# A change to a kernel

A Trainium2 kernel in raw Bass. Each change is traced through the code before it is run; then its result is given, and at the end why.

## The inputs

The reference program's inputs, by name, type and shape:

~~~text
L0_attn_x: float32 [8, 256, 128]
L0_attn_Wqkv: float32 [128, 384]
L0_attn_bqkv: float32 [384]
L0_attn_Wout: float32 [128, 128]
L0_attn_bout: float32 [128]
L0_ffn_gate_w: float32 [128, 16]
L0_ffn_gate_b: float32 [16]
L0_ffn_shared_wg: float32 [128, 64]
L0_ffn_shared_wu: float32 [128, 64]
L0_ffn_shared_wd: float32 [64, 128]
L0_ffn_experts_wg: float32 [16, 128, 64]
L0_ffn_experts_wu: float32 [16, 128, 64]
L0_ffn_experts_wd: float32 [16, 64, 128]
~~~

## The kernel

This version passes the check below. Parts that the changes do not touch are left out, as marked.

~~~python
import numpy as np
import concourse.bass as bass
from concourse import mybir
from contextlib import ExitStack
B, T, C, H, D = 8, 256, 128, 16, 8
E, I, TOPK = 16, 64, 2
P = 128
GB = 2
G = B // GB
GT = GB * T
NTB = GT // P
SB = T // P
NQ = 4
QB = H // NQ
NBLK = B * QB
LEAD = 4
NCH = E // 2 + 1
NCHUNKS = G * NCH
PRODUCTS = ((0, 0), (1, 0), (2, 0), (0, 1), (1, 1), (0, 2))
RUNS = (((0, 3, 0), (3, 2, 0), (5, 1, 0)), ((0, 3, 0), (3, 2, 1), (5, 1, 2)))
WRITES = sum(len(runs) for runs in RUNS)
TERMS = len(PRODUCTS)
PARTS = 3
KROWS = TERMS * D
MROW = 2 * KROWS
MROWS = 2 * PARTS
KALL = MROW + MROWS
SCALE = float(D) ** -0.5
EPS = 1e-5
CHLEAD = 6
ROUTE_STAGES = 7
SPLIT_STAGES = 5
SPLIT_PAUSE = 2
PART_STAGES = (1, 3, 4)
FIRST, LAST = -CHLEAD, NBLK + 1
LATE_A = {
# ... lines 37 to 41 left out
    "G4a": {1: -1, 2: 8, 3: 16},
}
EARLY_B = {
    "G4b": {1: -4, 2: 4, 3: 12},
    "G2b": {2: 5, 3: 13},
    "G3b": {2: 8, 3: 16},
    "G5": {0: -6, 1: -2, 2: 7, 3: 15},
    "G6": {0: -5, 1: 2, 2: 9, 3: 17},
    "T2": {0: 6, 1: 10, 2: 14, 3: 18, 4: 22, 5: 26, 6: 30, 7: 33},
    "O2": {0: 11, 1: 19, 2: 27, 3: 32},
}
SPLIT_BLOCK = {
    (1, 0, 0): -5, (1, 0, 1): -3, (1, 1, 0): -4, (1, 1, 1): -1,
    (2, 0, 0): 6, (2, 0, 1): 7, (2, 1, 0): 9, (2, 1, 1): 10,
    (3, 0, 0): 14, (3, 0, 1): 16, (3, 1, 0): 17, (3, 1, 1): 18,
}
NORMALISE_BLOCK = {2: 3, 3: 10}
RESIDUAL_BLOCK = (1, 8, 22, 23)
SCRATCH_BLOCK = {2: 0, 3: 3, 4: 8, 5: 11, 6: 17, 7: 20}
ROUTE_AHEAD = 1
ROUTE_FIRST = (0, 0, 3, 3, 3, 3, 3)
ROUTE_START = (4, 1, 1)
def late_a(blk):
    return [(kind, of) for kind, blocks in LATE_A.items() for of, at in blocks.items() if at == blk]
def early_b(blk):
    return [(kind, of) for kind, blocks in EARLY_B.items() for of, at in blocks.items() if at == blk]
def negated_half(blk):
    return blk // 2 + 1 if blk % 2 == 0 and blk // 2 + 1 in range(2 * B) else None
def transposed_half(blk):
    return negated_half(blk - 1)
def route_stages(blk, i):
    def place(g, stage):
        return EARLY_B["G5"][g] * NQ + (ROUTE_FIRST[stage] if g == 0 else ROUTE_START[g - 1] + stage)
    return [(g, stage) for g in range(G) for stage in range(ROUTE_STAGES) if place(g, stage) == blk * NQ + i]
def projected_tiles(b):
    first = 0 if b < B - 2 else SB * (b % GB)
    return first, SB * (b % GB + 1)
# ... lines 79 to 82 left out
    for blk in range(FIRST, LAST + 1):
# ... lines 84 to 98 left out
def layer_kernel(nc, x, wqk, wv, bias, wout, gate_w, gate_b, swg, swu, swd, ewg, ewu, ewd,
                 cos, sin, ident, identb, iota, kones, out):
    f32, f32r, bf16, u32 = mybir.dt.float32, mybir.dt.float32r, mybir.dt.bfloat16, mybir.dt.uint32
    ALU = mybir.AluOpType
    ACT = mybir.ActivationFunctionType
    AX = mybir.AxisListType
    A_USE, B_USE, S_USE = bank_uses()
    q_dram = nc.dram_tensor("q_parts", [B, 4, NQ, KROWS, T], bf16).ap()
    k_dram = nc.dram_tensor("k_parts", [B, 4, NQ, KROWS, T], bf16).ap()
    w_dram = nc.dram_tensor("route_w", [G, E, GT], f32).ap()
    ctx = ExitStack()
    with ctx:
        def sb(name, shape, dt=f32):
            return ctx.enter_context(nc.sbuf_tensor(name, shape, dt))
        def ps(name):
            return ctx.enter_context(nc.psum_tensor(name, [P, 512], f32))
        def sem(name):
            return ctx.enter_context(nc.semaphore(name))
        ident_sb = sb("ident_sb", [P, P])
# ... lines 118 to 147 left out
        probs = sb("probs", [P, 2 * NQ, SB * T])
        pv_sb = sb("pv_sb", [P, 2, T])
        rden = sb("rden", [P, 4, NQ * 2])
        attn = sb("attn", [P, SB, C])
        attnT = sb("attnT", [P, GT])
        th = sb("th", [P, 2, GT])
        gu = sb("gu", [P, 2, GT])
        hid_hi, hid_lo = sb("hid_hi", [P, 2, GT], f32r), sb("hid_lo", [P, 2, GT], f32r)
# ... lines 156 to 170 left out
        S1 = [ps("S1a"), ps("S1b")]
        S2 = [ps("S2a"), ps("S2b")]
        PV, FA, FB, Y = ps("PV"), ps("FA"), ps("FB"), ps("Y")
        ROPE_BANK = (S2[1], PV, S2[0], Y)
# ... lines 175 to 183 left out
        parts_done = [sem("parts_done0"), sem("parts_done1")]
        scratch_done = [sem("scratch_done0"), sem("scratch_done1")]
        hat_ld = [sem(f"hat_ld{i}") for i in range(4)]
        max_ld = [sem(f"max_ld{i}") for i in range(4)]
        spare_x_ready, spare_x_read = sem("spare_x_ready"), sem("spare_x_read")
        spare_v_ready, spare_v_read = sem("spare_v_ready"), sem("spare_v_read")
        spare_rope_ready, spare_rope_read = sem("spare_rope_ready"), sem("spare_rope_read")
        md_ready = sem("md_ready")
        s1_ready, s1_read, s2_ready, exp_done = sem("s1_ready"), sem("s1_read"), sem("s2_ready"), sem("exp_done")
        pv_done, pv_copied = sem("pv_done"), sem("pv_copied")
        fa_ready, fa_read, fb_ready, fb_read = sem("fa_ready"), sem("fa_read"), sem("fb_ready"), sem("fb_read")
        th_ready, gu_weighted, hid_hi_ready, hid_ready = sem("th_ready"), sem("gu_weighted"), sem("hid_hi_ready"), sem("hid_ready")
        down_done, y_copied, o_ready, out_done = sem("down_done"), sem("y_copied"), sem("o_ready"), sem("out_done")
        wtok_ready, wd_done, wbc_ld = sem("wtok_ready"), sem("wd_done"), [sem(f"wbc_ld{c}") for c in range(E // 2)]
        dve_step, pool_step = sem("dve_step"), sem("pool_step")
        block = ctx.enter_context(nc.Block())
        def chunk_group(n):
            return n // NCH, n % NCH
        def chunk_cols(c):
            return (0, I) if c == 0 else (I + (c - 1) * P, I + c * P)
        def split_stage(engine, queue, stage, w, g, slot):
            cols = slice(slot * T, (slot + 1) * T)
            whole, left, part = rope[:, w, 0, cols], rest[:, w, cols], [parts[:, w, k, cols] for k in range(PARTS)]
            if stage == 0:
                return engine.tensor_tensor(whole, whole, rope[:, w, 1, cols], ALU.add)
            if stage == 1:
# ... lines 210 to 218 left out
        def _(sp):
            sp.dma_start(x_sb[:, 0], x[0]).then_inc(ld_x[0], 16)
            sp.dma_start(ident_sb[:], ident).then_inc(ld_id, 16)
            sp.dma_start(x_sb[:, 1], x[1]).then_inc(ld_x[1], 16)
            sp.dma_start(bias_sb[:], bias).then_inc(ld_bias, 16)
# ... lines 224 to 267 left out
            def load_max(h):
                sp.wait_ge(s1_read, S_USE["M", h] + 1)
                if h >= 4:
                    sp.wait_ge(s2_ready, 2 * NQ * (h - 3))
                half = h % 2
                sp.dma_start(q_hat[MROW:KALL, (h // 2) % 2, NQ * half:NQ * (half + 1), :],
                             mT[0:MROWS * NQ, h % 2, :]).then_inc(max_ld[h % 4], 16)
            def load_route(g, c):
                sp.wait_ge(wd_done, 16 * (g + 1))
                if g == 1:
                    sp.wait_ge(up_split, 2)
                    sp.wait_ge(down_split, NCH)
                if g >= 2:
                    sp.wait_ge(gu_weighted, NCH * (g - 2) + c + 2)
                for e2 in range(2):
                    sp.dma_start(wbc[I * e2:I * (e2 + 1), g % 2, c],
                                 w_dram[g, 2 * c + e2].unsqueeze(0).broadcast_to([I, GT])).then_inc(wbc_ld[c], 16)
            scratch(0)
            load_hats(0)
# ... lines 287 to 308 left out
            sp.wait_ge(o_ready, G)
            sp.dma_start(out[G - 1][:, 0:SB, :], last[:, 0:SB, :]).then_inc(out_done, 16)
            sp.wait_ge(fa_read, A_USE["O1", B - 1] + 1)
            sp.dma_start(out[G - 1][:, SB:, :], last[:, SB:, :]).then_inc(out_done, 16)
            sp.wait_ge(out_done, 16 * (G + 1))
        @block.tensor
        def _(pe):
            def split_product(bank, w_hi, w_lo, m_hi, m_lo, start=True, stop=True):
                nc.tensor.matmul(bank, w_hi, m_hi, start=start, stop=False)
                nc.tensor.matmul(bank, w_lo, m_hi, start=False, stop=False)
                return nc.tensor.matmul(bank, w_hi, m_lo, start=False, stop=stop)
            def take_a(key):
                if A_USE[key]:
                    pe.wait_ge(fa_read, A_USE[key])
            def take_b(key):
                if B_USE[key]:
                    pe.wait_ge(fb_read, B_USE[key])
            def take_s(key):
                if S_USE[key] >= 2:
                    pe.wait_ge(s1_read, S_USE[key] - 1)
                return S1[S_USE[key] % 2]
            def fill_a(kind, g):
                gp = g % 2
                if kind == "G1":
                    take_a((kind, g))
                    for t in range(NTB):
                        pe.wait_ge(xn_ready, NTB * g + t + 1)
                        if g == 0 and t == 0:
                            pe.wait_ge(ld_id, 16)
                        last = nc.tensor.transpose(FA[:, t * P:(t + 1) * P], xn[:, gp, t, :], ident_sb[:])
                    last.then_inc(fa_ready, 1)
                elif kind in ("G2a", "G3a"):
                    w = 0 if kind == "G2a" else 2
                    pe.wait_ge(wqk_split, 1)
                    pe.wait_ge(xlo_ready, g + 1)
                    take_a((kind, g))
                    split_product(FA[:], wqk_hi[:, w, :], wqk_lo[:, w, :], xT_hi[:, gp], xT_lo[:, gp]).then_inc(fa_ready, 1)
                elif kind == "G4a":
                    if g == 0:
                        pe.wait_ge(ld_wv, 16)
                    take_a((kind, g))
                    for t in range(NTB):
                        last = nc.tensor.matmul(FA[:, t * P:(t + 1) * P], xT[:, gp, t * P:(t + 1) * P], wv_sb[:],
                                                start=True, stop=True)
                    last.then_inc(fa_ready, 1)
                elif kind == "T1":
                    pe.wait_ge(pv_copied, g + 1)
                    take_a((kind, g))
                    for t in range(SB):
                        for hg in range(2):
                            at = (2 * t + hg) * P
                            last = nc.tensor.transpose(FA[:, at:at + P], pv_sb[:, hg, t * P:(t + 1) * P], ident_sb[:])
                    last.then_inc(fa_ready, 1)
                elif kind == "O1":
                    pe.wait_ge(fb_read, B_USE["T2", g] + 1)
                    if g == 1:
                        pe.wait_ge(ld_wout, 16)
                    take_a((kind, g))
                    for t in range(*projected_tiles(g)):
                        last = nc.tensor.matmul(FA[:, t * P:(t + 1) * P], attnT[:, t * P:(t + 1) * P], wout_sb[:],
                                                start=True, stop=True)
                    last.then_inc(fa_ready, 1)
            def fill_b(kind, g):
                gp = g % 2
                if kind in ("G2b", "G3b"):
                    w = 1 if kind == "G2b" else 3
                    take_b((kind, g))
                    split_product(FB[:], wqk_hi[:, w, :], wqk_lo[:, w, :], xT_hi[:, gp], xT_lo[:, gp]).then_inc(fb_ready, 1)
                elif kind == "G4b":
                    if g == 0:
                        pe.wait_ge(ld_gate, 16 * (1 + NTB))
                    if g == 1:
                        pe.wait_ge(spare_x_read, 1)
                    else:
                        pe.wait_ge(fa_read, A_USE["G1", g] + 1)
                    take_b((kind, g))
                    for t in range(NTB):
                        last = nc.tensor.matmul(FB[32 * t:32 * t + 32, 0:P], gatew_sb[:], xT[:, gp, t * P:(t + 1) * P],
                                                start=True, stop=True)
                    last.then_inc(fb_ready, 1)
                elif kind == "G5":
                    take_b((kind, g))
                    pe.wait_ge(fb_read, B_USE["G4b", g] + 1)
                    nc.tensor.transpose(FB[:, 0:P], logitT[:], ident_sb[:]).then_inc(fb_ready, 1)
                elif kind == "G6":
                    pe.wait_ge(wtok_ready, g + 1)
                    take_b((kind, g))
                    nc.tensor.transpose(FB[0:NTB * E, 0:P], wtok[:].rearrange("p t e -> p (t e)"),
                                        ident_sb[:]).then_inc(fb_ready, 1)
                elif kind == "T2":
                    pe.wait_ge(fa_read, A_USE["T1", g] + 1)
                    take_b((kind, g))
                    for t in range(SB):
                        last = nc.tensor.transpose(FB[:, t * P:(t + 1) * P], attn[:, t, :], ident_sb[:])
                    last.then_inc(fb_ready, 1)
                elif kind == "O2":
                    pe.wait_ge(y_copied, g + 1)
                    take_b((kind, g))
                    for t in range(NTB):
                        last = nc.tensor.transpose(FB[:, t * P:(t + 1) * P], yT[:, gp, t * P:(t + 1) * P], ident_sb[:])
                    last.then_inc(fb_ready, 1)
            def maxima_to_rows(h):
                pe.wait_ge(md_ready, h + 1)
                if h == 0:
                    pe.wait_ge(ld_idb, 16)
                bank = take_s(("M", h)).bitcast(bf16)
                for t in range(SB):
                    last = nc.tensor.transpose(bank[0:MROWS * NQ, t * P:(t + 1) * P],
                                               md[:, t].rearrange("p r x j -> p (r x j)"), identb_sb[:])
                last.then_inc(s1_ready, 1)
            def max_scores(q, i):
                b, r, hg = q // QB, q % 2, (q // 2) % 2
                pair, slot = NQ * hg + i, b % 2
                if q % 2 == 0 and i == 0:
                    pe.wait_ge(hat_ld[(q // 2) % 4], 64 * (q // 8 + 1))
                bank = take_s(("max", q * NQ + i))
                for t in range(SB):
                    last = nc.tensor.matmul(bank[:, t * T:(t + 1) * T], q_hat[0:MROW, slot, pair, t * P:(t + 1) * P],
                                            k_hat[0:MROW, slot, pair, r, :], start=True, stop=True)
                last.then_inc(s1_ready, 1)
            def exp_scores(q, i):
                b, r, hg = q // QB, q % 2, (q // 2) % 2
                pair, slot, head = NQ * hg + i, b % 2, q * NQ + i
                if q % 2 == 0 and i == 0:
                    pe.wait_ge(max_ld[(q // 2) % 4], 16 * (q // 8 + 1))
                    if q == 0:
                        pe.wait_ge(ld_kones, 32)
                        pe.wait_ge(spare_rope_read, 4)
                if head >= 2:
                    pe.wait_ge(exp_done, head - 1)
                for s in range(SB):
                    last = nc.tensor.matmul(S2[head % 2][:, s * T:(s + 1) * T],
                                            k_hat[0:KALL, slot, pair, r, s * P:(s + 1) * P],
                                            q_hat[0:KALL, slot, pair, :], start=True, stop=True)
                last.then_inc(s2_ready, 1)
            def attend(q):
                b, r, hg = q // QB, q % 2, (q // 2) % 2
                if q % QB == 0:
                    if b < GB:
                        pe.wait_ge(spare_v_read, 1)
                    else:
                        pe.wait_ge(fa_read, A_USE["G4a", b // GB] + 1)
                    if b:
                        pe.wait_ge(pv_copied, b)
                pe.wait_ge(exp_done, NQ * (q + 1))
                for s in range(SB):
                    for j in range(NQ):
                        last = nc.tensor.matmul(PV[32 * j:32 * j + 32, hg * T:(hg + 1) * T],
                                                vx[:, (b // GB) % 2, SB * (b % GB) + s, r, NQ * hg + j, :],
                                                probs[:, (q % 2) * NQ + j, s * T:(s + 1) * T],
                                                start=(r == 0 and s == 0), stop=(r == 1 and s == SB - 1))
                last.then_inc(pv_done, 1)
            def up(n, which):
                g, c = chunk_group(n)
                lo, hi = chunk_cols(c)
                if n == 0:
                    pe.wait_ge(up_split, 1 if which == "hg" else 2)
                if c == 0:
                    pe.wait_ge(xlo_ready, g + 1)
# ... lines 468 to 475 left out
            def down(n):
# ... lines 477 to 486 left out
                split_product(Y[:], wd_hi[0:rows, c, :], wd_lo[0:rows, c, :], hid_hi[0:rows, n % 2, :],
                              hid_lo[0:rows, n % 2, :], c == 0, c == NCH - 1).then_inc(down_done, 1)
            def spare_transposes():
                for t in range(NTB):
                    pe.wait_ge(xn_ready, NTB + t + 1)
                    last = nc.tensor.transpose(Y[:, t * P:(t + 1) * P], xn[:, 1, t, :], ident_sb[:])
                last.then_inc(spare_x_ready, 1)
            def spare_values():
                pe.wait_ge(ld_wv, 16)
                pe.wait_ge(fa_read, A_USE["G1", 0] + 1)
                for t in range(NTB):
                    last = nc.tensor.matmul(S2[0][:, t * P:(t + 1) * P], xT[:, 0, t * P:(t + 1) * P], wv_sb[:],
                                            start=True, stop=True)
                last.then_inc(spare_v_ready, 1)
            def spare_rope(at):
                if at == 0:
                    pe.wait_ge(xlo_ready, 2)
                if ROPE_BANK[at] is S2[0]:
                    pe.wait_ge(spare_v_read, 1)
                if ROPE_BANK[at] is Y:
                    pe.wait_ge(spare_x_read, 1)
                split_product(ROPE_BANK[at][:], wqk_hi[:, at, :], wqk_lo[:, at, :],
                              xT_hi[:, 1], xT_lo[:, 1]).then_inc(spare_rope_ready, 1)
            fill_a("G1", 0)
            pe.wait_ge(wqk_split, 1)
            pe.wait_ge(xlo_ready, 1)
            for kind in ("G2", "G3"):
                fill_b(kind + "b", 0)
                fill_a(kind + "a", 0)
            spare_transposes()
            fill_b("G4b", 0)
            for blk in range(FIRST, LAST + 1):
                n, q = blk + CHLEAD, blk + LEAD
                for i in range(NQ):
                    if i == 1 and 0 <= blk - 1 < NBLK:
                        attend(blk - 1)
                    if i == 2:
                        for kind, g in early_b(blk):
                            fill_b(kind, g)
                    if i == 3 and 0 <= n - 2 < NCHUNKS:
                        down(n - 2)
                    if i == 3:
                        for kind, g in late_a(blk):
                            fill_a(kind, g)
                    if 0 <= blk < NBLK:
                        exp_scores(blk, i)
                    if 0 <= q < NBLK:
                        max_scores(q, i)
                    if i == 0 and n < NCHUNKS:
                        up(n, "hg")
                    if i == 2 and n == 0:
                        spare_values()
                    if i == 0 and n == 1:
                        for at in range(4):
# ... lines 541 to 546 left out
        def _(act):
# ... lines 548 to 550 left out
            def read_a(kind, g):
                gp = g % 2
                if kind == "G1":
                    act.wait_ge(fa_ready, A_USE[kind, g] + 1)
                    if g >= 2:
                        act.wait_ge(fb_ready, B_USE["hu", NCH * (g - 1) - 1] + 1)
                    nc.scalar.activation(xT_hi[:, gp, :], FA[:], ACT.Copy).then_inc(xhi_ready, 1)
                    if g == 0:
                        act.wait_ge(xlo_ready, 1)
                    nc.scalar.activation(xT[:, gp, :], FA[:], ACT.Copy).then_inc(fa_read, 1)
                elif kind == "G4a":
                    act.wait_ge(fa_ready, A_USE[kind, g] + 1)
                    v = FA[:].rearrange("p (t a r d) -> p t a r d", t=NTB, r=2, d=D)
                    nc.scalar.activation(vx[:, gp, :, 0, :, 0:D], v[:, :, :, 0, :], ACT.Copy)
                    nc.scalar.activation(vx[:, gp, :, 1, :, 2 * D:3 * D], v[:, :, :, 1, :], ACT.Copy).then_inc(fa_read, 1)
            def read_b(kind, g):
                if kind == "G4b":
                    if g == 0:
                        act.wait_ge(ld_gate, 16 * (1 + NTB))
                    act.wait_ge(fb_ready, B_USE[kind, g] + 1)
                    nc.scalar.activation(logitT[:], FB[:, 0:P], ACT.Identity,
                                         bias=gateb_sb[:, 0:1]).then_inc(fb_read, 1)
                elif kind == "G5":
                    act.wait_ge(fb_ready, B_USE[kind, g] + 1)
                    nc.scalar.activation(sig[:].rearrange("p t e -> p (t e)"), FB[:, 0:P], ACT.Exp,
                                         scale=-1.0).then_inc(fb_read, 1)
                elif kind == "G6":
                    act.wait_ge(fb_ready, B_USE[kind, g] + 1)
                    if g:
                        act.wait_ge(wd_done, 16 * g)
                    nc.scalar.activation(wT[:], FB[0:NTB * E, 0:P], ACT.Copy).then_inc(fb_read, 1)
                    act.wait_ge(fb_read, B_USE[kind, g] + 1)
                    act.dma_start(w_dram[g].rearrange("e (b t) -> b e t", t=P), wT[:]).then_inc(wd_done, 16)
                elif kind == "T2":
                    act.wait_ge(fb_ready, B_USE[kind, g] + 1)
                    nc.scalar.activation(attnT[:, (g % GB) * T:(g % GB + 1) * T], FB[:, 0:T], ACT.Identity,
                                         bias=bias_sb[:, 4:5]).then_inc(fb_read, 1)
                elif kind == "O2":
                    act.wait_ge(fb_ready, B_USE[kind, g] + 1)
                    if g:
                        act.wait_ge(o_ready, g)
                    nc.scalar.activation(y_tok[:], FB[:], ACT.Copy).then_inc(fb_read, 1)
            act.wait_ge(stats_ready, 1)
            nc.scalar.activation(std[:, 0], veps[:, 0], ACT.Sqrt).then_inc(std_ready, 1)
            act.wait_ge(ld_wqk, 16)
            nc.scalar.activation(wqk_hi[:], wqk_sb[:], ACT.Copy).then_inc(wqk_hi_ready, 1)
            act.wait_ge(stats_ready, 2)
            nc.scalar.activation(std[:, 1], veps[:, 1], ACT.Sqrt).then_inc(std_ready, 1)
            read_a("G1", 0)
            act.wait_ge(ld_up, 64)
            nc.scalar.activation(wg_hi[:], wg_sb, ACT.Copy).then_inc(up_hi_ready, 1)
            nc.scalar.activation(wu_hi[:], wu_sb, ACT.Copy).then_inc(up_hi_ready, 1)
            act.wait_ge(ld_down, 32)
            nc.scalar.activation(wd_hi[0:I, 0, :], wd_sb[0:I, 0, :], ACT.Copy)
            nc.scalar.activation(wd_hi[:, 1:, :], wd_sb[:, 1:, :], ACT.Copy).then_inc(down_hi_ready, 1)
            for w in range(2):
                act.wait_ge(rope_added, w + 1)
                nc.scalar.activation(parts[:, w, 0, 0:T], rope[:, w, 0, 0:T], ACT.Copy).then_inc(parts_done[0], 1)
                if w == 0:
                    act.wait_ge(spare_x_ready, 1)
                    nc.scalar.activation(xT_hi[:, 1, :], Y[:], ACT.Copy)
                    nc.scalar.activation(xT[:, 1, :], Y[:], ACT.Copy).then_inc(spare_x_read, 1)
                    read_b("G4b", 0)
            for w in range(2):
                act.wait_ge(rest_ready, w + 1)
                nc.scalar.activation(parts[:, w, 1, 0:T], rest[:, w, 0:T], ACT.Copy).then_inc(parts_done[0], 1)
            act.wait_ge(stats_ready, 3)
            nc.scalar.activation(std[:, 2:], veps[:, 2:], ACT.Sqrt).then_inc(std_ready, 1)
            def exponentials(head):
                act.wait_ge(s2_ready, head + 1)
                if head >= 2 * NQ and head % NQ == 0:
                    act.wait_ge(pv_done, head // NQ - 1)
                nc.scalar.activation(probs[:, head % (2 * NQ), :], S2[head % 2][:], ACT.Exp,
                                     scale=SCALE).then_inc(exp_done, 1)
            for blk in range(FIRST, LAST + 1):
                n = blk + CHLEAD
                for i in range(NQ):
                    if i == 1 and n < NCHUNKS:
                        rows = I if n % NCH == 0 else P
                        act.wait_ge(fa_ready, A_USE["hg", n] + 1)
                        if n >= 2:
                            act.wait_ge(fb_read, B_USE["hu", n - 2] + 1)
                        nc.scalar.activation(th[0:rows, n % 2, :], FA[0:rows, :], ACT.Tanh, scale=0.5).then_inc(th_ready, 1)
                    if i == 3:
                        for kind, g in late_a(blk):
                            read_a(kind, g)
                    if 0 <= blk < NBLK:
                        exponentials(blk * NQ + i)
                    if i == 1 and blk >= 1 and blk % QB == 0:
                        b = blk // QB - 1
                        act.wait_ge(pv_done, QB * (b + 1))
                        if b:
                            act.wait_ge(fa_ready, A_USE["T1", b - 1] + 1)
                        nc.scalar.activation(pv_sb[:].rearrange("p a t -> p (a t)"), PV[:], ACT.Copy).then_inc(pv_copied, 1)
                    if i == 1:
                        for kind, g in early_b(blk):
                            read_b(kind, g)
                    if i == 2 and n == 0:
                        act.wait_ge(spare_v_ready, 1)
                        act.wait_ge(vx_const, 1)
                        v = S2[0][:].rearrange("p (t a r d) -> p t a r d", t=NTB, r=2, d=D)
                        nc.scalar.activation(vx[:, 0, :, 0, :, 0:D], v[:, :, :, 0, :], ACT.Copy)
                        nc.scalar.activation(vx[:, 0, :, 1, :, 2 * D:3 * D], v[:, :, :, 1, :], ACT.Copy).then_inc(spare_v_read, 1)
                    if i == 2 and 0 <= n - 1 < NCHUNKS:
                        rows = I if (n - 1) % NCH == 0 else P
                        act.wait_ge(gu_weighted, n)
                        if n >= 3:
                            act.wait_ge(down_done, n - 2)
                        nc.scalar.activation(hid_hi[0:rows, (n - 1) % 2, :], gu[0:rows, (n - 1) % 2, :],
                                             ACT.Copy).then_inc(hid_hi_ready, 1)
                    if i == 3 and 0 <= n - 2 < NCHUNKS and (n - 2) % NCH == NCH - 1:
                        g = (n - 2) // NCH
                        act.wait_ge(down_done, NCH * (g + 1))
                        if g >= 2:
                            act.wait_ge(fb_ready, B_USE["O2", g - 2] + 1)
                        nc.scalar.activation(yT[:, g % 2, :], Y[:], ACT.Identity, bias=bias_sb[:, 5:6]).then_inc(y_copied, 1)
        @block.vector
        def _(dve):
            steps = [0]
            def step(instruction):
                steps[0] += 1
                instruction.then_inc(dve_step, 1)
            def settled():
                dve.wait_ge(dve_step, steps[0])
            def after(instruction):
                step(instruction)
                settled()
            def moments(gs):
                for g in gs:
                    dve.wait_ge(ld_x[g], 16)
                    for t in range(NTB):
                        last = nc.vector.bn_stats(stats[:, g, t, :], x_sb[:, g, t, :])
                step(last)
            def variances(gs):
                settled()
                for g in gs:
                    for t in range(NTB):
                        last = nc.vector.bn_aggr(mv[:, g, t, :], stats[:, g, t, :])
                after(last)
                nc.vector.tensor_scalar(veps[:, gs[0]:gs[-1] + 1], mv[:, gs[0]:gs[-1] + 1, :, 1], EPS, None,
                                        ALU.add).then_inc(stats_ready, 1)
            def inverse_std(gs, count):
                dve.wait_ge(std_ready, count)
                after(nc.vector.reciprocal(rstd[:, gs[0]:gs[-1] + 1], std[:, gs[0]:gs[-1] + 1]))
            def normalise(g):
                if g >= 2:
                    dve.wait_ge(resid_ready, g - 1)
                for t in range(NTB):
                    nc.vector.tensor_scalar(xn[:, g % 2, t, :], x_sb[:, g, t, :], mv[:, g, t, 0:1],
                                            rstd[:, g, t:t + 1], ALU.subtract, ALU.mult).then_inc(xn_ready, 1)
            def route(g, stage):
                s16, t2 = sig[:, :, 0:E], top[:, :, 0:TOPK]
                if stage == 0:
                    dve.wait_ge(fb_read, B_USE["G5", g] + 1)
                    step(nc.vector.tensor_scalar(s16, s16, 1.0, None, ALU.add))
                elif stage == 1:
                    settled()
                    step(nc.vector.reciprocal(s16, s16))
                elif stage == 2:
                    settled()
                    for t in range(NTB):
                        last = nc.vector.max(top[:, t, :], sig[:, t, 0:E])
                    step(last)
                elif stage == 3:
                    settled()
                    for t in range(NTB):
                        last = nc.vector.max_index(topi[:, t, :], top[:, t, :], sig[:, t, 0:E])
                    step(nc.vector.tensor_tensor(den2[:], top[:, :, 0:1], top[:, :, 1:2], ALU.add))
                elif stage == 4:
                    settled()
                    nc.vector.tensor_copy(topf[:], topi[:, :, 0:TOPK])
                    step(nc.vector.reciprocal(den2[:], den2[:]))
                elif stage == 5:
                    settled()
                    nc.vector.scalar_tensor_tensor(tsel[:], t2, 0.5, den2[:].broadcast_to([P, NTB, TOPK]), ALU.mult, ALU.mult)
                    if g == 0:
                        dve.wait_ge(ld_iota, 16)
                    step(nc.vector.tensor_tensor(
                        wsel[:], iota_sb[:].unsqueeze(1).unsqueeze(1).broadcast_to([P, NTB, TOPK, E]),
                        topf[:].unsqueeze(3).broadcast_to([P, NTB, TOPK, E]), ALU.is_equal))
                elif stage == 6:
                    settled()
                    after(nc.vector.tensor_tensor(wsel[:], wsel[:], tsel[:].unsqueeze(3).broadcast_to([P, NTB, TOPK, E]),
                                                  ALU.mult))
                    nc.vector.tensor_tensor(wtok[:], wsel[:, :, 0, :], wsel[:, :, 1, :], ALU.add).then_inc(wtok_ready, 1)
            def maxima_to_rows(h):
                if h >= 2:
                    dve.wait_ge(max_ld[(h - 2) % 4], 16 * ((h - 2) // 4 + 1))
                use = S_USE["M", h]
                dve.wait_ge(s1_ready, use + 1)
                nc.vector.tensor_copy(mT[0:MROWS * NQ, h % 2, :],
                                      S1[use % 2].bitcast(bf16)[0:MROWS * NQ, 0:T]).then_inc(s1_read, 1)
            def read_spare_rope(w):
                dve.wait_ge(parts_done[1], PARTS * (1 + w))
                for half in range(2):
                    at = 2 * w + half
                    dve.wait_ge(spare_rope_ready, at + 1)
                    nc.vector.scalar_tensor_tensor(rope[:, w, half, :], ROPE_BANK[at][:], bias_sb[:, at:at + 1],
                                                   (cos_sb, sin_sb)[half][:], ALU.add, ALU.mult).then_inc(spare_rope_read, 1)
            def read_a(kind, g):
                if kind in ("G2a", "G3a"):
                    w = 0 if kind == "G2a" else 1
                    if g:
                        dve.wait_ge(parts_done[1], PARTS * (2 * g - 1 + w))
                    dve.wait_ge(fa_ready, A_USE[kind, g] + 1)
                    nc.vector.scalar_tensor_tensor(rope[:, w, 0, :], FA[:], bias_sb[:, 2 * w:2 * w + 1], cos_sb[:],
                                                   ALU.add, ALU.mult).then_inc(fa_read, 1)
                elif kind == "O1":
                    first, end = projected_tiles(g)
                    into = resid[:, (g // GB) % 2, first:end, :].rearrange("p t c -> p (t c)")
                    dve.wait_ge(resid_ready, g // GB + 1)
                    if g == B - 1:
                        dve.wait_ge(o_ready, G)
                    dve.wait_ge(fa_ready, A_USE[kind, g] + 1)
                    nc.vector.tensor_tensor(into, into, FA[:, first * P:end * P], ALU.add).then_inc(fa_read, 1)
                elif kind == "T1":
                    dve.wait_ge(fa_ready, A_USE[kind, g] + 1)
                    both = FA[:].rearrange("p (u a k) -> p u a k", u=2 * SB, k=2 * D)
                    after(nc.vector.reciprocal(rden[:], both[:, :, :, D]))
                    if g:
                        dve.wait_ge(fb_ready, B_USE["T2", g - 1] + 1)
                    nc.vector.tensor_tensor(attn[:].rearrange("p t (u a d) -> p (t u) a d", u=2, d=D),
                                            both[:, :, :, 0:D],
                                            rden[:].unsqueeze(3).broadcast_to([P, 2 * SB, 2 * NQ, D]),
                                            ALU.mult).then_inc(fa_read, 1)
            def read_b(kind, g):
                if kind in ("G2b", "G3b"):
                    w = 0 if kind == "G2b" else 1
                    if g == 0:
                        dve.wait_ge(ld_rope, 32)
                        dve.wait_ge(ld_bias, 16)
                    dve.wait_ge(fb_ready, B_USE[kind, g] + 1)
                    nc.vector.scalar_tensor_tensor(rope[:, w, 1, :], FB[:], bias_sb[:, 2 * w + 1:2 * w + 2], sin_sb[:],
                                                   ALU.add, ALU.mult).then_inc(fb_read, 1)
            nc.vector.memset(k_hat[0:MROW, 0].rearrange("p a r t -> p (a r t)").bitcast(u32), 0).then_inc(hat_zeroed, 1)
            moments([0])
# ... lines 787 to 793 left out
            dve.wait_ge(xhi_ready, 1)
            nc.vector.tensor_tensor(xT_lo[:, 0, :], FA[:], xT_hi[:, 0, :].bitcast(f32), ALU.subtract).then_inc(xlo_ready, 1)
            inverse_std([1], 2)
            normalise(1)
            moments([2])
            for w, kind in enumerate(("G2", "G3")):
                read_b(kind + "b", 0)
                read_a(kind + "a", 0)
                dve.wait_ge(fa_read, A_USE[kind + "a", 0] + 1)
                dve.wait_ge(fb_read, B_USE[kind + "b", 0] + 1)
                split_stage(nc.vector, dve, 0, w, 0, 0).then_inc(rope_added, 1)
                if w == 0:
# ... lines 806 to 814 left out
            for blk in range(FIRST, LAST + 1):
# ... lines 816 to 819 left out
                for i in range(NQ):
                    if i == 0 and 0 <= n - 1 < NCHUNKS:
                        m = n - 1
                        rows = I if m % NCH == 0 else P
                        dve.wait_ge(fb_ready, B_USE["hu", m] + 1)
                        dve.wait_ge(fa_read, A_USE["hg", m] + 1)
                        if m >= 2:
                            dve.wait_ge(hid_ready, m - 1)
                        nc.vector.tensor_tensor(gu[0:rows, m % 2, :], FB[0:rows, :], th[0:rows, m % 2, :],
                                                ALU.mult).then_inc(fb_read, 1)
                    if i == 3:
                        for kind, g in late_a(blk):
# ... lines 832 to 835 left out
                    if 0 <= q < NBLK:
# ... lines 837 to 840 left out
                        nc.vector.tensor_reduce(mx[:, (q // QB) % 2, (q // 2) % 2, :, q % 2, i],
                                                S1[use % 2][:].rearrange("p (t s) -> p t s", t=SB),
                                                axis=AX.X, op=ALU.max).then_inc(s1_read, 1)
                    if i == 0 and transposed_half(blk) is not None:
                        maxima_to_rows(transposed_half(blk))
                    if i == 0 and n < NCHUNKS:
                        rows = I if n % NCH == 0 else P
                        dve.wait_ge(th_ready, n + 1)
                        nc.vector.scalar_tensor_tensor(th[0:rows, n % 2, :], th[0:rows, n % 2, :], 1.0,
                                                       FA[0:rows, :], ALU.add, ALU.mult).then_inc(fa_read, 1)
                    if i == 1:
                        for kind, g in early_b(blk):
                            read_b(kind, g)
                    for g, stage in route_stages(blk, i):
                        route(g, stage)
        @block.gpsimd
        def _(pool):
            steps = [0]
            def after(instruction):
                steps[0] += 1
                instruction.then_inc(pool_step, 1)
                pool.wait_ge(pool_step, steps[0])
            nc.gpsimd.memset(gatew_sb[:], 0.0)
# ... lines 864 to 873 left out
            def split_batch(w, g, slot, first, end):
                kind = ("G2", "G3")[w]
                if first == 0:
                    if g == 1:
                        pool.wait_ge(spare_rope_read, 2 * (w + 1))
                    else:
                        pool.wait_ge(fa_read, A_USE[kind + "a", g] + 1)
                        pool.wait_ge(fb_read, B_USE[kind + "b", g] + 1)
                for stage in range(first, end):
                    instruction = split_stage(nc.gpsimd, pool, stage, w, g, slot)
# ... lines 884 to 889 left out
            def negate_maxima(h):
# ... lines 891 to 893 left out
                left = mrest[:].rearrange("p (a j) -> p a j", j=NQ)
                pool.wait_ge(s1_read, S_USE["max", 2 * NQ * (h + 1) - 1] + 1)
                if h:
                    pool.wait_ge(s1_ready, S_USE["M", h - 1] + 1)
                after(nc.gpsimd.tensor_scalar(part[0], m, -1.0, 1.0, ALU.mult, ALU.mult))
                after(nc.gpsimd.tensor_tensor(left, m, part[0], ALU.add))
                after(nc.gpsimd.tensor_scalar(part[1], left, -1.0, 1.0, ALU.mult, ALU.mult))
                after(nc.gpsimd.tensor_tensor(left, left, part[1], ALU.add))
                nc.gpsimd.tensor_scalar(part[2], left, -1.0, 1.0, ALU.mult, ALU.mult).then_inc(md_ready, 1)
            def residual(g):
                pool.wait_ge(xn_ready, NTB * (g + 1))
                if g >= 2:
                    pool.wait_ge(out_done, 16 * (g - 1))
                nc.gpsimd.tensor_tensor(resid[:, g % 2], x_sb[:, g], xn[:, g % 2], ALU.add).then_inc(resid_ready, 1)
            def xt_low(g):
                if g == 1:
                    pool.wait_ge(spare_x_read, 1)
                else:
                    pool.wait_ge(fa_read, A_USE["G1", g] + 1)
                nc.gpsimd.tensor_tensor(xT_lo[:, g % 2, :], xT[:, g % 2, :], xT_hi[:, g % 2, :].bitcast(f32),
                                        ALU.subtract).then_inc(xlo_ready, 1)
            def down_low(c):
                rows = I if c == 0 else P
                if c == 0:
                    pool.wait_ge(down_hi_ready, 1)
                nc.gpsimd.tensor_tensor(wd_lo[0:rows, c, :], wd_sb[0:rows, c, :], wd_hi[0:rows, c, :].bitcast(f32),
                                        ALU.subtract).then_inc(down_split, 1)
# ... lines 921 to 924 left out
            for blk in range(FIRST, LAST + 1):
# ... lines 926 to 929 left out
                if 0 <= m < NCHUNKS:
                    g, c = chunk_group(m)
                    pool.wait_ge(fb_read, B_USE["hu", m] + 1)
                    if c == 0:
                        nc.gpsimd.tensor_scalar(gu[0:I, m % 2, :], gu[0:I, m % 2, :], 0.5, 1.0,
# ... lines 935 to 965 left out
def score_order():
    half, parity, j, d = np.unravel_index(np.arange(C), (2, 2, NQ, D))
    return (8 * half + 2 * j + parity) * D + d
def rope_tables():
    d = score_order() % D
    freq = (np.float32(1.0) / np.float32(10000.0) ** (np.arange(0, D, 2, dtype=np.float32) / np.float32(D))).astype(np.float32)
    angle = (np.arange(T, dtype=np.float32)[None, :] * freq[d % (D // 2)][:, None]).astype(np.float32)
    sign = np.where(d < D // 2, -1.0, 1.0).astype(np.float32)[:, None]
    return (np.tile(np.cos(angle).astype(np.float32), (1, GB)),
            np.tile((np.sin(angle) * sign).astype(np.float32), (1, GB)))
def kernel(**inputs):
# ... lines 977 to 989 left out
    arrays = {
# ... lines 991 to 1002 left out
        "iota": np.tile(np.arange(E, dtype=np.float32), (P, 1)),
# ... lines 1004 to 1007 left out
    for name, array in arrays.items():
        array = np.ascontiguousarray(array)
        feeds[f"in_{name}"] = array
        args.append(nc.dram_tensor(f"in_{name}", array.shape, mybir.dt.from_np(array.dtype), kind="ExternalInput").ap())
    args.append(nc.dram_tensor("out", [G, P, NTB, C], mybir.dt.float32, kind="ExternalOutput").ap())
# ... lines 1013 to 1016 left out
~~~

## The check

Each version is built for the chip and then run in the instruction-level simulator with its race detector on. The run must end, and the outputs must be finite and agree with the reference within bounds. A version can fail by a data race, a semaphore race, a deadlock, NaN or inf, wrong values, a read of memory that it has not written, or a refusal by the build. The simulator fills memory that was never written with NaN and refuses most reads of bytes that still belong to an earlier tile. The race detector takes semaphore waits and drains, with what follows from them, as order. Queue order serves between TensorE's matmuls and transposes, except in the row-tile case below; on another engine it does not order a compute instruction's write after an earlier compute instruction's read, whatever the distance. It also counts as data races, when nothing orders them, two engines on one PSUM bank and 32-partition quadrant, reads included; two matmuls from different row tiles of one tiling mode into one bank and quadrant; and two Pool instructions in which different Q7 cores both read or both write the same 16 partitions, the cores being counted from each operand's start partition. A wait on an engine's compute instruction covers its earlier compute instructions. Most reads of SBUF or PSUM bytes last written under another tensor's name are refused, padding included.

## Change 1, to the kernel above

~~~diff
--- before.py
+++ after.py
@@ -48,6 +48,7 @@
     "G5": {0: -6, 1: -2, 2: 7, 3: 15},
     "G6": {0: -5, 1: 2, 2: 9, 3: 17},
     "T2": {0: 6, 1: 10, 2: 14, 3: 18, 4: 22, 5: 26, 6: 30, 7: 33},
+    "T1b": {7: 31},
     "O2": {0: 11, 1: 19, 2: 27, 3: 32},
 }
 SPLIT_BLOCK = {
@@ -59,6 +60,9 @@
 RESIDUAL_BLOCK = (1, 8, 22, 23)
 SCRATCH_BLOCK = {2: 0, 3: 3, 4: 8, 5: 11, 6: 17, 7: 20}
 ROUTE_AHEAD = 1
+NO_MAXIMA = NBLK - LEAD
+FOUR_BANKS = NBLK - 2
+LAST_ROUNDINGS = NO_MAXIMA + CHLEAD - 1
 ROUTE_FIRST = (0, 0, 3, 3, 3, 3, 3)
 ROUTE_START = (4, 1, 1)
 def late_a(blk):
@@ -190,13 +194,16 @@
         spare_rope_ready, spare_rope_read = sem("spare_rope_ready"), sem("spare_rope_read")
         md_ready = sem("md_ready")
         s1_ready, s1_read, s2_ready, exp_done = sem("s1_ready"), sem("s1_read"), sem("s2_ready"), sem("exp_done")
-        pv_done, pv_copied = sem("pv_done"), sem("pv_copied")
+        pv_done, pv_copied, pv_half_copied = sem("pv_done"), sem("pv_copied"), sem("pv_half_copied")
         fa_ready, fa_read, fb_ready, fb_read = sem("fa_ready"), sem("fa_read"), sem("fb_ready"), sem("fb_read")
         th_ready, gu_weighted, hid_hi_ready, hid_ready = sem("th_ready"), sem("gu_weighted"), sem("hid_hi_ready"), sem("hid_ready")
         down_done, y_copied, o_ready, out_done = sem("down_done"), sem("y_copied"), sem("o_ready"), sem("out_done")
         wtok_ready, wd_done, wbc_ld = sem("wtok_ready"), sem("wd_done"), [sem(f"wbc_ld{c}") for c in range(E // 2)]
         dve_step, pool_step = sem("dve_step"), sem("pool_step")
         block = ctx.enter_context(nc.Block())
+        def exp_bank(head):
+            banks = S2 + S1 if head >= NQ * FOUR_BANKS else S2
+            return banks[head % len(banks)]
         def chunk_group(n):
             return n // NCH, n % NCH
         def chunk_cols(c):
@@ -355,7 +362,7 @@
                     pe.wait_ge(pv_copied, g + 1)
                     take_a((kind, g))
                     for t in range(SB):
-                        for hg in range(2):
+                        for hg in range(2) if g < B - 1 else (1,):
                             at = (2 * t + hg) * P
                             last = nc.tensor.transpose(FA[:, at:at + P], pv_sb[:, hg, t * P:(t + 1) * P], ident_sb[:])
                     last.then_inc(fa_ready, 1)
@@ -395,6 +402,12 @@
                     take_b((kind, g))
                     nc.tensor.transpose(FB[0:NTB * E, 0:P], wtok[:].rearrange("p t e -> p (t e)"),
                                         ident_sb[:]).then_inc(fb_ready, 1)
+                elif kind == "T1b":
+                    pe.wait_ge(pv_half_copied, 1)
+                    take_b((kind, g))
+                    for t in range(SB):
+                        last = nc.tensor.transpose(FB[:, 2 * t * P:(2 * t + 1) * P], pv_sb[:, 0, t * P:(t + 1) * P], ident_sb[:])
+                    last.then_inc(fb_ready, 1)
                 elif kind == "T2":
                     pe.wait_ge(fa_read, A_USE["T1", g] + 1)
                     take_b((kind, g))
@@ -434,10 +447,15 @@
                     if q == 0:
                         pe.wait_ge(ld_kones, 32)
                         pe.wait_ge(spare_rope_read, 4)
-                if head >= 2:
-                    pe.wait_ge(exp_done, head - 1)
+                if head < NQ * FOUR_BANKS + 2:
+                    if head >= 2:
+                        pe.wait_ge(exp_done, head - 1)
+                elif head < NQ * FOUR_BANKS + 4:
+                    pe.wait_ge(s1_read, len(S_USE))
+                else:
+                    pe.wait_ge(exp_done, head - 3)
                 for s in range(SB):
-                    last = nc.tensor.matmul(S2[head % 2][:, s * T:(s + 1) * T],
+                    last = nc.tensor.matmul(exp_bank(head)[:, s * T:(s + 1) * T],
                                             k_hat[0:KALL, slot, pair, r, s * P:(s + 1) * P],
                                             q_hat[0:KALL, slot, pair, :], start=True, stop=True)
                 last.then_inc(s2_ready, 1)
@@ -450,6 +468,8 @@
                         pe.wait_ge(fa_read, A_USE["G4a", b // GB] + 1)
                     if b:
                         pe.wait_ge(pv_copied, b)
+                if q == NBLK - 2:
+                    pe.wait_ge(pv_half_copied, 1)
                 pe.wait_ge(exp_done, NQ * (q + 1))
                 for s in range(SB):
                     for j in range(NQ):
@@ -517,6 +537,9 @@
             fill_b("G4b", 0)
             for blk in range(FIRST, LAST + 1):
                 n, q = blk + CHLEAD, blk + LEAD
+                if FOUR_BANKS <= blk < NBLK:
+                    for i in range(NQ):
+                        exp_scores(blk, i)
                 for i in range(NQ):
                     if i == 1 and 0 <= blk - 1 < NBLK:
                         attend(blk - 1)
@@ -528,7 +551,7 @@
                     if i == 3:
                         for kind, g in late_a(blk):
                             fill_a(kind, g)
-                    if 0 <= blk < NBLK:
+                    if 0 <= blk < FOUR_BANKS:
                         exp_scores(blk, i)
                     if 0 <= q < NBLK:
                         max_scores(q, i)
@@ -620,7 +643,7 @@
                 act.wait_ge(s2_ready, head + 1)
                 if head >= 2 * NQ and head % NQ == 0:
                     act.wait_ge(pv_done, head // NQ - 1)
-                nc.scalar.activation(probs[:, head % (2 * NQ), :], S2[head % 2][:], ACT.Exp,
+                nc.scalar.activation(probs[:, head % (2 * NQ), :], exp_bank(head)[:], ACT.Exp,
                                      scale=SCALE).then_inc(exp_done, 1)
             for blk in range(FIRST, LAST + 1):
                 n = blk + CHLEAD
@@ -636,12 +659,16 @@
                             read_a(kind, g)
                     if 0 <= blk < NBLK:
                         exponentials(blk * NQ + i)
-                    if i == 1 and blk >= 1 and blk % QB == 0:
+                    if i == 1 and 1 <= blk < NO_MAXIMA and blk % QB == 0:
                         b = blk // QB - 1
                         act.wait_ge(pv_done, QB * (b + 1))
                         if b:
                             act.wait_ge(fa_ready, A_USE["T1", b - 1] + 1)
                         nc.scalar.activation(pv_sb[:].rearrange("p a t -> p (a t)"), PV[:], ACT.Copy).then_inc(pv_copied, 1)
+                    if i == 1 and blk == NBLK:
+                        act.wait_ge(pv_done, NBLK)
+                        act.wait_ge(pv_half_copied, 1)
+                        nc.scalar.activation(pv_sb[:, 1, :], PV[:, T:], ACT.Copy).then_inc(pv_copied, 1)
                     if i == 1:
                         for kind, g in early_b(blk):
                             read_b(kind, g)
@@ -651,7 +678,7 @@
                         v = S2[0][:].rearrange("p (t a r d) -> p t a r d", t=NTB, r=2, d=D)
                         nc.scalar.activation(vx[:, 0, :, 0, :, 0:D], v[:, :, :, 0, :], ACT.Copy)
                         nc.scalar.activation(vx[:, 0, :, 1, :, 2 * D:3 * D], v[:, :, :, 1, :], ACT.Copy).then_inc(spare_v_read, 1)
-                    if i == 2 and 0 <= n - 1 < NCHUNKS:
+                    if i == 2 and 0 <= n - 1 < LAST_ROUNDINGS:
                         rows = I if (n - 1) % NCH == 0 else P
                         act.wait_ge(gu_weighted, n)
                         if n >= 3:
@@ -763,6 +790,9 @@
                         dve.wait_ge(o_ready, G)
                     dve.wait_ge(fa_ready, A_USE[kind, g] + 1)
                     nc.vector.tensor_tensor(into, into, FA[:, first * P:end * P], ALU.add).then_inc(fa_read, 1)
+                elif kind == "T1" and g == B - 1:
+                    dve.wait_ge(fa_ready, A_USE[kind, g] + 1)
+                    attention_half(FA, 1).then_inc(fa_read, 1)
                 elif kind == "T1":
                     dve.wait_ge(fa_ready, A_USE[kind, g] + 1)
                     both = FA[:].rearrange("p (u a k) -> p u a k", u=2 * SB, k=2 * D)
@@ -773,7 +803,22 @@
                                             both[:, :, :, 0:D],
                                             rden[:].unsqueeze(3).broadcast_to([P, 2 * SB, 2 * NQ, D]),
                                             ALU.mult).then_inc(fa_read, 1)
+            def attention_half(bank, hg):
+                both = bank[:].rearrange("p (t u a k) -> p t u a k", t=SB, u=2, k=2 * D)[:, :, hg]
+                rden_half = rden[:].rearrange("p (t u) a -> p t u a", u=2)[:, :, hg]
+                after(nc.vector.reciprocal(rden_half, both[:, :, :, D]))
+                attn_half = attn[:].rearrange("p t (u a d) -> p t u a d", u=2, d=D)[:, :, hg]
+                return nc.vector.tensor_tensor(attn_half, both[:, :, :, 0:D],
+                                               rden_half.unsqueeze(3).broadcast_to([P, SB, 2 * NQ, D]), ALU.mult)
+            def round_hidden(m):
+                dve.wait_ge(gu_weighted, m + 1)
+                dve.wait_ge(down_done, m - 1)
+                nc.vector.tensor_copy(hid_hi[:, m % 2, :], gu[:, m % 2, :]).then_inc(hid_hi_ready, 1)
             def read_b(kind, g):
+                if kind == "T1b":
+                    dve.wait_ge(fb_ready, B_USE[kind, g] + 1)
+                    dve.wait_ge(fb_ready, B_USE["T2", g - 1] + 1)
+                    attention_half(FB, 0).then_inc(fb_read, 1)
                 if kind in ("G2b", "G3b"):
                     w = 0 if kind == "G2b" else 1
                     if g == 0:
@@ -848,9 +893,19 @@
                         dve.wait_ge(th_ready, n + 1)
                         nc.vector.scalar_tensor_tensor(th[0:rows, n % 2, :], th[0:rows, n % 2, :], 1.0,
                                                        FA[0:rows, :], ALU.add, ALU.mult).then_inc(fa_read, 1)
+                    if i == 1 and blk == NO_MAXIMA:
+                        dve.wait_ge(pv_done, blk)
+                        dve.wait_ge(fa_ready, A_USE["T1", B - 3] + 1)
+                        nc.vector.tensor_copy(pv_sb[:].rearrange("p a t -> p (a t)"), PV[:]).then_inc(pv_copied, 1)
+                    if i == 1 and blk == NBLK - 2:
+                        dve.wait_ge(pv_done, blk)
+                        dve.wait_ge(fa_ready, A_USE["T1", B - 2] + 1)
+                        nc.vector.tensor_copy(pv_sb[:, 0, :], PV[:, 0:T]).then_inc(pv_half_copied, 1)
                     if i == 1:
                         for kind, g in early_b(blk):
                             read_b(kind, g)
+                    if i == 2 and LAST_ROUNDINGS <= n - 1 < NCHUNKS:
+                        round_hidden(n - 1)
                     for g, stage in route_stages(blk, i):
                         route(g, stage)
         @block.gpsimd
~~~

### Trace

1. Hunks, with NBLK = 32, NCHUNKS = 36, NO_MAXIMA = 28, FOUR_BANKS = 30, LAST_ROUNDINGS = 33, n = blk + 6.
- EARLY_B gains "T1b" {7: 31}, one more FB use.
- New constants, semaphore pv_half_copied, exp_bank: heads 120 to 127 cycle over S2[0], S2[1], S1[0], S1[1].
- fill_a T1 for g = 7 transposes only hg 1 into FA; fill_b T1b transposes pv_sb[:, 0] into FB.
- exp_scores: new waits and exp_bank; attend(30) waits pv_half_copied; PE issues the four exp_scores of blocks 30 and 31 at block start.
- ACT: exponentials read exp_bank; the PV copy runs for blk < 28 only; a half copy at blk 32; hid_hi rounding for chunks below 33.
- DVE: attention_half, round_hidden for chunks 33 to 35, T1b read, PV copies at blk 28 and 30.

2. exp banks. Heads 120, 121 wait exp_done 119, 120 and take banks 120 % 4 = 0 and 1, S2[0] and S2[1], last read by heads 118 and 119. Heads 122, 123 take S1[0], S1[1] after `s1_read >= len(S_USE)`. The last max use is q = 31 at blk 27; negated_half(28) = 15, so the last M use is near blk 29. Each S use increments s1_read once on DVE (reduce or mT copy), so len(S_USE) is the final count, reached by blk 29 or shortly after; bank_uses is left out. Heads 124 to 127 wait exp_done 121 to 124, which are the exps of heads 120 to 123 on the same banks. Bank reuse is closed.

3. Does hoisting deadlock? At blk 30, PE needs exp_done 119 and 120, that is ACT through blk 29 i = 3. ACT in blk 29 needs no PE work later than blk 29; the tanh of n = 35 at i = 1 needs up(35, "hg"), which is at PE blk 29 i = 0. ACT exp 120 waits pv_done 29, attend(28), issued in PE blk 29. At blk 31, head 127 needs exp 123 at ACT blk 30 i = 3, fed by PE blk 30. ACT exp 124 waits pv_done 30, attend(29), PE blk 30 i = 1. No cycle here.

4. pv_copied counts. ACT copies at blk 4 to 24 give 1 to 6, the DVE copy at blk 28 gives 7, the ACT half copy at blk 32 gives 8. Is increment 7 ordered after increment 6? The DVE copy waits `pv_done >= 28`, attend(27), which follows attend(24) and its `pv_copied >= 6`. Increment 8 waits pv_done 32, after attend(28) waited `pv_copied >= 7`. The counts are unambiguous, and attend(28), at PE blk 29 i = 1, is held until the DVE copy of PV ends.

5. The half copy at DVE blk 30 i = 1 reads `PV[:, 0:T]` after `pv_done >= 30`, attend(29). The Trainium skill, PSUM — Partial Sum Buffer, states that two engines in one bank and quadrant collide even at different columns. The next PV writer, attend(30), waits `pv_half_copied >= 1`, so the bank is kept apart. attend(30) starts with start=True, which clears bits and leaves hg 0 data, already copied. The write of pv_sb[:, 0] follows `fa_ready >= A_USE["T1", 6] + 1`, the PE transposes that read batch 6. The T1 block is in the omitted LATE_A lines. T2[6] at blk 30 i = 2 waits for the T1 6 read and late_a runs at i = 3, so T1 6 lies at blk 29 or earlier. The ACT write of pv_sb[:, 1] at blk 32 waits pv_half_copied, which carries the same order; T1b reads only hg 0.

6. T1b on FB. PE blk 31 i = 2 takes FB after the previous reader by take_b, and writes columns 0:128 and 256:384. attention_half(FB, 0) views 512 columns as t = 2, u = 2, a = 8, k = 16; u = 0 is exactly those columns. For FA, hg 1 writes at (2t + 1)·128, matching u = 1. No unwritten column is read. ACT read_b has no T1b branch and DVE increments fb_read once. The FB uses around it are T2 6 (blk 30, ACT read), T1b (DVE), O2 3 (blk 32, ACT); each increment follows a PE fill that waited on the one before. attn hg 0 is written after `fb_ready >= B_USE["T2", 6] + 1`. T2 7 waits fa_read for T1 7, a later DVE instruction, which covers the T1b write. attn hg 1 is written later on DVE than the wait on T2 6. rden halves are disjoint; the earlier rden reader, the T1 6 multiply, signals fa_read, which T2 6 waited on, and T1b waits for T2 6.

7. round_hidden(m) for m = 33, 34, 35 at DVE blk 28, 29, 30, i = 2. m % 9 = 6, 7, 8, so full 128 rows is right. It waits `gu_weighted >= m + 1` and `down_done >= m - 1`, the same as ACT's n and n − 2 with n = m + 1. Is hid_hi_ready ordered across the two engines? ACT's last increment is chunk 32 (count 33) at blk 27 i = 2; DVE's first is chunk 33. Its own waits reach Pool's weighting of chunk 33 and down(31). Other paths: DVE blk 28 i = 0 reads FB for hu 33 with `hid_ready >= 32` (chunk 31), and waits `th_ready >= n + 1 = 35` for n = 34. That tanh is ACT blk 28 i = 1, later on ACT than the chunk 32 rounding, and a wait on an engine's compute instruction covers its earlier compute instructions. This reads n = blk + 6 on DVE, defined in omitted lines 816 to 819; round_hidden uses the same n, so whichever shift applies, th_ready for chunk m + 1 precedes it. ACT issues tanh of chunk 34 after rounding 32. The increments are ordered.

8. Write-after-read on gu: the DVE multiply for m + 2 overwrites gu slot after `hid_ready >= m + 1`, which presumably follows the rounding through Pool's omitted lines. Deadlock: round_hidden(33) at blk 28 needs down(31), PE blk 27 i = 3, and Pool's weighting of 33, which needs fb_read hu 33 from DVE blk 28 i = 0. The Pool lines are left out. The DVE copy at blk 28 i = 1 needs attend(27), PE blk 28 i = 1, and PE ahead of that needs only up(34), fed by blk 27 reads.

9. Legality and values. The DVE tensor_copy writes hid_hi, dtype f32r, from fp32 gu. The Trainium skill does not say whether VectorE may write float32r, nor how it rounds. hid_lo is formed from hid_hi in omitted lines, so a different rounding is absorbed if it is the difference. PV copies have one PSUM input and fp32 SBUF output; the attention multiply has one PSUM and one SBUF tensor. One more semaphore is added. If bank_uses builds B_USE from early_b, T1b is counted; its lines are left out.

10. Weighing. No fault follows from the printed lines. The riskiest new access is the DVE read of `PV[:, 0:T]` between attend(29) and attend(30), closed by `pe.wait_ge(pv_half_copied, 1)`. Next is the shared hid_hi_ready count, closed by the th_ready wait. Remaining doubt lies in omitted schedule lines and the f32r write. The forecast is a pass.

Verdict before the run: it passes the check (chance of passing: 66 in 100).

### Result

The version passed the check. It also gave the right result on a Trainium2 chip.

## Why change 1 passed

A near version failed with a data race:

~~~text
PsumBankConflict: PSUM bank conflict (core 0): PE WRITE(PV) and the earlier DVE READ(PV) both use PSUM bank 4, partitions 0-31, and nothing orders them: the earlier instruction is DVE instruction #385 and engine PE is only synchronized with DVE instructions through #383.
Prior Instruction I-3811 : DVE TensorCopy wait:S[fa_ready]>=58 out=[dt.float32@pv_sb_set:[[512, 128], [1, 256]]] in=[dt.float32@PV_set:[[512, 128], [1, 256]]]  update:S[pv_half_copied]++1
[cut]
~~~

From that version to this one:

~~~diff
--- before.py
+++ after.py
@@ -469,4 +469,6 @@
                     if b:
                         pe.wait_ge(pv_copied, b)
+                if q == NBLK - 2:
+                    pe.wait_ge(pv_half_copied, 1)
                 pe.wait_ge(exp_done, NQ * (q + 1))
                 for s in range(SB):
@@ -896,6 +898,6 @@
                         dve.wait_ge(fa_ready, A_USE["T1", B - 3] + 1)
                         nc.vector.tensor_copy(pv_sb[:].rearrange("p a t -> p (a t)"), PV[:]).then_inc(pv_copied, 1)
-                    if i == 0 and blk == NBLK - 1:
-                        dve.wait_ge(pv_done, blk - 1)
+                    if i == 1 and blk == NBLK - 2:
+                        dve.wait_ge(pv_done, blk)
                         dve.wait_ge(fa_ready, A_USE["T1", B - 2] + 1)
                         nc.vector.tensor_copy(pv_sb[:, 0, :], PV[:, 0:T]).then_inc(pv_half_copied, 1)
~~~

The riskiest addition is the DVE copy `pv_sb[:, 0, :], PV[:, 0:T]`, taken in the middle of the last batch. `attend(29)` ends the hg 0 columns 0:256 and `attend(30)` starts the hg 1 columns 256:512 of the same bank. The check's rule, which the Trainium skill page "PSUM — Partial Sum Buffer" also states as measured, is that two engines on one bank and quadrant collide even at disjoint columns. The copy is bracketed on both sides: `dve.wait_ge(pv_done, blk)` with blk = 30 places it after attend(29), and `if q == NBLK - 2: pe.wait_ge(pv_half_copied, 1)` holds attend(30) until it completes; attend(31) follows in PE queue order.

The near version had no such PE wait and issued the copy at `i == 0 and blk == NBLK - 1`, still waiting only for pv_done 30. The message names that copy, I-3811 updating pv_half_copied, against an unordered PE write to PV, partitions 0-31, with PE synchronized only through DVE #383. The write is a j = 0 matmul of attend(30): pv_done 30 covers attend(29), and attend(31) follows the T1b wait on pv_half_copied in PE order. The message is cut before it names the matmul. Whether the earlier placement is needed besides the wait: not run.

The trace in hindsight. Step 5 decided it: it applied the bank-and-quadrant rule to the half copy and closed it with `pe.wait_ge(pv_half_copied, 1)`, the line the near version lacked. Step 8 was false in one detail: ahead of attend(27), PE block 28 issues not only up(34) but also `exp_scores(28, 0)`, which waits on max_ld and on `exp_done >= 111`; the pass shows that no deadlock follows. Steps 2 and 6 rested on the left-out bank_uses, step 5 inferred the T1 block from left-out LATE_A lines, steps 7 and 8 rested on left-out DVE and Pool lines, and step 9 left the float32r write open. The pass settles that T1b is counted in B_USE and that nothing deadlocks; the build accepted the DVE copy into hid_hi, and the chip run gave the right result with it.

To carry over. When part of a PSUM bank is evacuated early while matmuls go on filling its other columns, check that the next TensorE write to that bank and quadrant waits on the copy's semaphore, and that the copy waits on the last write before it; disjoint columns do not separate them.
